# A change to a kernel

A Trainium2 kernel in raw Bass. Each change is traced through the code before it is run; then its result is given, and at the end why.

## The kernel

This version passes the check below. Parts that the changes do not touch are left out, as marked.

~~~python
from contextlib import ExitStack, contextmanager
import numpy as np
import concourse.bass as bass
from concourse import mybir
F32 = mybir.dt.float32
F16 = mybir.dt.float16
BF16 = mybir.dt.bfloat16
I32 = mybir.dt.int32
ALU = mybir.AluOpType
ACT = mybir.ActivationFunctionType
AX = mybir.AxisListType
ds = bass.ds
P = 128
D = 128
BIG = 3.0e38
LN_EPS = 1e-05
class Chain:
    def __init__(self, eng, sem, done=0):
        self.eng, self.sem, self.done, self.offset = eng, sem, done, 0
    def link(self, ins):
        ins.then_inc(self.sem, 1)
        self.done += 1
        self.eng.wait_ge(self.sem, self.offset + self.done)
    def mark(self, ins):
        ins.then_inc(self.sem, 1)
        self.done += 1
    def settle(self):
        self.eng.wait_ge(self.sem, self.offset + self.done)
    def enter(self, i, steps):
        self.offset, self.first, self.steps = i * steps, self.done, steps
# ... lines 31 to 33 left out
def flat(ap):
    return ap.rearrange("p a b -> p (a b)")
def over_last(ap, n):
    return ap.unsqueeze(2).to_broadcast([ap.shape[0], ap.shape[1], n])
def over_mid(ap, n):
    return ap.unsqueeze(1).to_broadcast([ap.shape[0], n, ap.shape[1]])
# ... lines 40 to 42 left out
def signal(nc, name):
    num = turn.pop(0)
    handle = nc.alloc_semaphore(name=name, num=num)
    yield handle
    nc.gpsimd.sem_clear(handle)
    nc.release_semaphore(handle)
    turn.append(num)
def free(eng, *sems, by=1):
    for sem in sems:
# ... lines 52 to 54 left out
        self.N, self.E = nodes, edges
        self.NT = -(-nodes // P)
        self.NP = self.NT * P
        self.EP = max(p for p in range(1, P + 1) if edges % p == 0 and (edges // p) % 4 == 0)
        self.ET = edges // self.EP
        most = (edges + self.NT * (P - 1)) // P
# ... lines 61 to 64 left out
        self.row = sb(f"{name}_row", [P, s.T], I32)
# ... lines 66 to 88 left out
        def _(dve):
            chain = Chain(dve, k.s_const)
            dve.wait_ge(k.s_iota, 4)
            chain.link(dve.tensor_scalar(k.upto[:, :], k.ident[:, :], 0.0, -1.0, ALU.is_le, ALU.mult))
            chain.link(dve.tensor_scalar(k.ident[:, :], k.ident[:, :], 0.0, None, ALU.is_equal))
            chain.link(dve.memset(k.ones16[:, :], 1.0))
            chain.link(dve.memset(k.zeros16[:, :], 0.0))
            chain.link(dve.memset(k.ones[:, :], 1.0))
def bucket_edges(nc, k, order, key_d, node_d, type_d, name, refine):
    s = k.s
    T, NT, EP, ET = s.T, s.NT, s.EP, s.ET
    CH = 500
    NCH = NT * ET // CH
    half = NCH // 4
# ... lines 103 to 105 left out
        def sb(n, shape, dt):
            return ctx.enter_context(nc.sbuf_tensor(f"{name}_{n}", shape, dt))
        def sem(n):
            return ctx.enter_context(signal(nc, f"{name}_{n}"))
# ... lines 110 to 113 left out
        low = sb("low", [EP, ET], I32)
        bucket = sb("bucket", [EP, ET], F16)
        U = sb("U", [EP, ET], F32)
        W = sb("W", [EP, ET], F32)
# ... lines 118 to 120 left out
        outer = ExitStack()
# ... lines 122 to 136 left out
            s_in = sem("s_in")
# ... lines 138 to 141 left out
            s_out = sem("s_out")
# ... lines 143 to 223 left out
        PER, SETS = 4, 4
# ... lines 225 to 229 left out
        s_w = [sem(f"s_w{h}") for h in range(SETS)]
# ... lines 231 to 308 left out
def sort_tiles(nc, k, order):
    s = k.s
    T = s.T
    B = -(-T // P)
# ... lines 313 to 315 left out
    with ExitStack() as ctx:
        def sb(n, shape, dt):
            return ctx.enter_context(nc.sbuf_tensor(f"st_{n}", shape, dt))
        def sem(n):
            return ctx.enter_context(signal(nc, f"st_{n}"))
# ... lines 321 to 333 left out
        s_d, s_key = sem("s_d"), sem("s_key")
        s_bc, s_less, s_rank, s_hot, s_mv, s_out = (pair_of(n) for n in (
            "s_bc", "s_less", "s_rank", "s_hot", "s_mv", "s_out"))
# ... lines 337 to 346 left out
        with nc.Block() as block:
            @block.vector
            def _(dve):
                c = Chain(dve, s_d)
                U, W = k.pair[:, :, 0], k.pair[:, :, 1]
# ... lines 352 to 367 left out
                def spread(i, h):
                    dve.wait_ge(s_rank[h], i + 2)
                    dve.wait_ge(s_mv[h], i + 1)
                    dve.tensor_tensor(hot[:, h, :, :], over_mid(k.iota[:, :], G),
                                      over_last(k.psum[:, 4 + h, 0:G], P), ALU.is_equal).then_inc(s_hot[h], 1)
# ... lines 373 to 429 left out
        s_tr, s_rows, s_flags, s_back, s_cuts, s_d2 = (
            sem(n) for n in ("s_tr", "s_rows", "s_flags", "s_back", "s_cuts", "s_d2"))
        s_wide, s_oh, s_w, s_ohs, s_ws = (pair_of(n) for n in ("s_wide", "s_oh", "s_w", "s_ohs", "s_ws"))
        rows = sb("rows", [P, B, P], F32)
# ... lines 434 to 510 left out
class Kit:
    def __init__(self, nc, ctx, s):
        self.s = s
        def sb(n, shape, dt):
            return ctx.enter_context(nc.sbuf_tensor(n, shape, dt))
        self.sb = sb
        self.iota = sb("iota", [P, P], F32)
        self.iota16 = sb("iota16", [P, s.T], F16)
        self.iota_p = sb("iota_p", [P, 1], F32)
        self.ident = sb("ident", [P, P], F32)
        self.upto = sb("upto", [P, P], F16)
        self.ones16 = sb("ones16", [P, P], F16)
        self.zeros16 = sb("zeros16", [P, P], F16)
        self.ones = sb("ones", [P, P], F32)
        self.psum = ctx.enter_context(nc.psum_tensor("psum", [P, 8, 512], F32))
# ... lines 526 to 535 left out
            def _(pe):
                for c in range(chunks):
                    if c >= 8:
                        pe.wait_ge(s_taken[c % 2], (c - 8) // 2 + 1)
                    produce(pe, c, c % 8).then_inc(s_full, 1)
            @block.scalar
            def _(act):
                for c in range(0, chunks, 2):
                    act.wait_ge(s_full, c + 1)
                    take(lambda dst, src: act.activation(dst, src, ACT.Copy), c, c % 8).then_inc(s_taken[0], 1)
            @block.vector
            def _(dve):
                for c in range(1, chunks, 2):
                    dve.wait_ge(s_full, c + 1)
                    take(lambda dst, src: dve.tensor_copy(dst, src), c, c % 8).then_inc(s_taken[1], 1)
def chunked(n, size):
    return [(a, min(size, n - a)) for a in range(0, n, size)]
def transpose_all(nc, k, name, src, dst):
    parts = chunked(k.s.NT, 4)
    def produce(pe, c, bank):
        a, n = parts[c]
        for j in range(n):
            last = pe.transpose(k.psum[:, bank, j * P:(j + 1) * P], src[:, a + j, :], k.ident[:, :])
        return last
    def take(copy, c, bank):
        a, n = parts[c]
        return copy(dst[:, a * P:(a + n) * P], k.psum[:, bank, 0:n * P])
    banked(nc, k, name, len(parts), produce, take)
# ... lines 564 to 571 left out
    def take(copy, c, bank):
        a, n = parts[c]
        return copy(flat(dst[:, a:a + n, :]), k.psum[:, bank, 0:n * P])
# ... lines 575 to 585 left out
    def take(copy, c, bank):
        a, n = parts[c]
        return copy(dst(a, n), k.psum[:, bank, 0:n * width].rearrange("p (a b) -> p a b", b=width))
    banked(nc, k, name, len(parts), produce, take)
def typed_linear(nc, k, name, x_t, w_d, out, silu=False):
# ... lines 591 to 596 left out
        s_w = ctx.enter_context(signal(nc, f"{name}_s_w"))
# ... lines 598 to 603 left out
            def _(sp):
                sp.dma_start(w[:, :, :], w_d.rearrange("t i o -> i t o")).then_inc(s_w, 16)
# ... lines 606 to 625 left out
            def _(act):
                act.wait_ge(s_mm, types)
                if silu:
                    act.activation(xm[:, 0, :], acc, ACT.Sigmoid).then_inc(s_sig, 1)
                else:
                    act.activation(out[:, :], acc, ACT.Copy)
def layer_norm(nc, k, name, x, gain=None, shift=None):
    s = k.s
    NT = s.NT
# ... lines 635 to 639 left out
        s_d = ctx.enter_context(signal(nc, f"{name}_s_d"))
# ... lines 641 to 659 left out
            def _(act):
                act.wait_ge(s_x, 1)
                act.activation(sq[:, :, :], x[:, :, :], ACT.Square).then_inc(s_a, 1)
                act.wait_ge(s_x, 2)
                act.activation(r[:, :], v[:, :], ACT.Sqrt).then_inc(s_a, 1)
GRP = 4
# ... lines 666 to 671 left out
def attend_rows(nc, k, name, order, rows, table, width, score, at, heads, queries, acc, peaks=None):
    s = k.s
    NT = s.NT
# ... lines 675 to 680 left out
    HW = hw + 1
    FW = heads * HW
    SLOTS = TG + 1
# ... lines 684 to 695 left out
    with ExitStack() as ctx:
        def sb(n, shape, dt):
            return ctx.enter_context(nc.sbuf_tensor(f"{name}_{n}", shape, dt))
        def sem(n):
            return ctx.enter_context(signal(nc, f"{name}_{n}"))
# ... lines 701 to 709 left out
        prod = sb("prod", [P, 2, GRP * qw], F32)
        scores = sb("scores", [P, 2, lanes], F32)
# ... lines 712 to 718 left out
        top = sb("top", [P, heads, SLOTS], F32)
# ... lines 720 to 724 left out
        peak = sb("peak", [P, GRP * heads], F32)
# ... lines 726 to 1152 left out
NEG_SLOPE = 0.2
def load_rows(nc, k, name, pairs, fill=()):
    with ExitStack() as ctx:
        s_in = ctx.enter_context(signal(nc, f"{name}_s_in"))
        with nc.Block() as block:
            @block.sync
            def _(sp):
                for dst, src in pairs:
                    sp.dma_start(dst, src).then_inc(s_in, 16)
                sp.wait_ge(s_in, 16 * len(pairs))
            @block.vector
            def _(dve):
                for where, value in fill:
                    dve.memset(where, value)
def row_bcast(vec):
    return vec.unsqueeze(0).to_broadcast([P, vec.shape[0]])
def steps(nc, name, body):
    with ExitStack() as ctx:
        s_d = ctx.enter_context(signal(nc, f"{name}_s_d"))
        with nc.Block() as block:
            @block.vector
            def _(dve):
                body(Chain(dve, s_d).link, dve)
def relation_weights(nc, k, name, w_d, pri_d, out, pri):
    heads, rels, hs = w_d.shape[0], w_d.shape[1], w_d.shape[2]
    with ExitStack() as ctx:
        s_z = ctx.enter_context(signal(nc, f"{name}_s_z"))
        s_in = ctx.enter_context(signal(nc, f"{name}_s_in"))
        s_d = ctx.enter_context(signal(nc, f"{name}_s_d"))
        n_in = 16 * heads * (2 if pri is not None else 1)
        with nc.Block() as block:
            @block.vector
            def _(dve):
                dve.memset(out[:, :, :], 0.0).then_inc(s_z, 1)
                if pri is not None:
                    c = Chain(dve, s_d)
                    dve.wait_ge(s_in, n_in)
                    c.link(dve.tensor_scalar(pri[:, :], pri[:, :], 1.0 / float(np.sqrt(hs)), None, ALU.mult))
                    c.link(dve.tensor_tensor(out[:, :, :], out[:, :, :], over_last(pri[:, :], D), ALU.mult))
            @block.sync
            def _(sp):
                sp.wait_ge(s_z, 1)
                for h in range(heads):
                    at = slice(h * hs, (h + 1) * hs)
# ... lines 1197 to 1200 left out
def relation_table(nc, k, name, k_t, v_t, wk, wv, table):
    s = k.s
    rels = wk.shape[1]
    half = rels // 2
    rows = table.rearrange("(n r) c -> n r c", r=rels)
# ... lines 1206 to 1231 left out
            def _(act):
                for j in range(s.NT):
                    empty(act, j, 0, lambda d, x: act.activation(d, x, ACT.Copy)).then_inc(s_a, 1)
            @block.vector
            def _(dve):
                for j in range(s.NT):
                    empty(dve, j, 1, lambda d, x: dve.tensor_copy(d, x)).then_inc(s_v, 1)
            @block.sync
            def _(sp):
                for j in range(s.NT):
                    sp.wait_ge(s_a, j + 1)
                    sp.wait_ge(s_v, j + 1)
                    sp.dma_start(rows[j * P:(j + 1) * P, :, :], out[:, j % 2, :, :]).then_inc(s_st[j % 2], 16)
                sp.wait_ge(s_st[0], 16 * ((s.NT + 1) // 2))
                sp.wait_ge(s_st[1], 16 * (s.NT // 2))
def store_table(nc, k, name, src, table, fill=()):
    load_rows(nc, k, name, [(table.rearrange("(t p) c -> p t c", p=P), src)], fill)
def graph_transformer(nc, k, l, X, order, W, table):
    s = k.s
    NT, NP = s.NT, s.NP
    heads, rels = W["pri"].shape[1], W["pri"].shape[2]
    FW = D + heads
    n = f"g{l}"
    with ExitStack() as outer:
        def sb(nm, shape, dt, where=outer):
            return where.enter_context(nc.sbuf_tensor(f"{n}_{nm}", shape, dt))
        acc = sb("acc", [P, NT * FW], F32)
        with ExitStack() as ctx:
            q3 = sb("q3", [P, 3, NP], BF16, ctx)
            with ExitStack() as c2:
                x_t = sb("x_t", [P, NP], F32, c2)
# ... lines 1263 to 1306 left out
                def _(act):
                    act.activation(sk[:, :], sk[:, :], ACT.Sigmoid).then_inc(s_sk, 1)
# ... lines 1309 to 1329 left out
def adjacency(nc, k, order, counts):
    s = k.s
    T, NT, NP = s.T, s.NT, s.NP
    RING, BATCH = 4, 16
    rows = counts.rearrange("(t p) c -> t p c", p=P)
    parts = columns_of(NP)
    half = 4 * 512
    acc = flat(k.psum[:, :, :])
    with ExitStack() as ctx:
        def sb(n, shape, dt):
            return ctx.enter_context(nc.sbuf_tensor(f"adj_{n}", shape, dt))
        def sem(n):
            return ctx.enter_context(signal(nc, f"adj_{n}"))
# ... lines 1343 to 1348 left out
        s_wide, s_hot, s_zero, s_tile, s_d = (sem(n) for n in ("s_wide", "s_hot", "s_zero", "s_tile", "s_d"))
# ... lines 1350 to 1353 left out
            def _(pool):
                pool.iota(wide[:, :], [[1, NP]], base=-(NP // 2), channel_multiplier=0,
                          allow_small_or_imprecise_dtypes=True).then_inc(s_wide, 1)
# ... lines 1357 to 1400 left out
            def _(sp):
                for j in range(NT):
                    for h in range(2):
                        sp.wait_ge(s_cum[h], j + 2)
                    sp.dma_start(rows[j], cum[:, j % 3, :]).then_inc(s_st[j % 3], 16)
                for h in range(3):
                    sp.wait_ge(s_st[h], 16 * ((NT + 2 - h) // 3))
def neighbours(nc, k, X, counts, adj_t, total, degree):
    s = k.s
    NT, NP = s.NT, s.NP
    RING = 3
    rows = counts.rearrange("(t p) c -> t p c", p=P)
# ... lines 1413 to 1415 left out
    before = {(side, j): i for i, (side, j, b, _, _) in reversed(list(enumerate(groups))) if b == sides[side][0][0]}
    WB = 4 * 512
    with ExitStack() as ctx:
        def sb(n, shape, dt):
            return ctx.enter_context(nc.sbuf_tensor(f"nb_{n}", shape, dt))
        def sem(n):
            return ctx.enter_context(signal(nc, f"nb_{n}"))
# ... lines 1423 to 1425 left out
        part = sb("part", [P, NT], F32)
        s_in = [sem(f"s_in{q}") for q in range(1 + RING)]
        s_st = [sem(f"s_st{h}") for h in range(2)]
        s_a, s_tr, s_act, s_total, s_d = (sem(n) for n in ("s_a", "s_tr", "s_act", "s_total", "s_d"))
        steps_of = [(side, j) for side in range(2) for j in range(NT)]
        def ends(i):
            side, j = steps_of[i]
            return before[side, j] + len(sides[side])
        def bank_of(g):
            side, _, b, _, _ = groups[g]
# ... lines 1436 to 1438 left out
        with nc.Block() as block:
            @block.sync
            def _(sp):
                def store(i):
                    side, j = steps_of[i]
                    at, n = sides[side][0][1], width(i)
# ... lines 1445 to 1448 left out
                for i, (side, j) in enumerate(steps_of):
                    at, n, q = sides[side][0][1], width(i), i % (RING + 1)
                    if i >= RING + 1:
                        sp.wait_ge(s_a, i - RING + 1)
                    sp.dma_start(cum[:, q, 0:n], rows[j][:, at:at + n]).then_inc(s_in[q], 16)
# ... lines 1454 to 1460 left out
            def _(dve):
                c = Chain(dve, s_d)
                c.link(dve.memset(degree[:, :], 0.0))
                def degrees(i):
                    side, j = steps_of[i]
                    at, n = sides[side][0][1] // P, width(i) // P
                    dve.wait_ge(s_act, ends(i))
                    c.link(dve.tensor_reduce(part[:, at:at + n], flip[:, i % 2, 0:n, :], AX.X, ALU.add))
                    c.link(dve.tensor_tensor(degree[:, at:at + n], degree[:, at:at + n], part[:, at:at + n], ALU.add))
                for i, (side, j) in enumerate(steps_of):
                    q, n = i % (RING + 1), width(i)
                    dve.wait_ge(s_in[q], 16 * (i // (RING + 1) + 1))
                    if i >= 2:
                        dve.wait_ge(s_tr, ends(i - 2))
                    if j == 0:
                        dve.tensor_copy(a[:, i % 2, 0:n], cum[:, q, 0:n]).then_inc(s_a, 1)
                    else:
                        dve.tensor_tensor(a[:, i % 2, 0:n], cum[:, q, 0:n], cum[:, (i - 1) % (RING + 1), 0:n],
                                          ALU.subtract).then_inc(s_a, 1)
# ... lines 1480 to 1486 left out
            def _(pe):
                for g, (side, j, b, at, n) in enumerate(groups):
# ... lines 1489 to 1495 left out
                    if j >= 1:
                        pe.wait_ge(s_act, g - len(sides[side]) + 1)
# ... lines 1498 to 1504 left out
            def _(act):
                for g, (side, j, b, at, n) in enumerate(groups):
                    i = side * NT + j
                    at -= sides[side][0][1]
                    if i >= 2 and g == before[side, j]:
                        act.wait_ge(s_st[i % 2], 16 * (i // 2))
                        act.wait_ge(s_d, 2 * (i - 1) + 1)
                    act.wait_ge(s_tr, g + 1)
                    act.activation(flip[:, i % 2, at // P:(at + n) // P, :],
                                   k.psum[:, bank_of(g), 0:n].rearrange("p (a b) -> p a b", b=P), ACT.Copy).then_inc(s_act, 1)
                    if g == before[1, 0] - 1:
                        act.activation(total[:, 0:WB], flat(k.psum[:, 0:4, :]), ACT.Copy).then_inc(s_total, 1)
def sage(nc, k, X, W, adj, adj_t):
    s = k.s
    NT = s.NT
    with ExitStack() as outer:
        def sb(nm, shape, dt, where=outer):
            return where.enter_context(nc.sbuf_tensor(f"sage_{nm}", shape, dt))
# ... lines 1523 to 1526 left out
        x_t = sb("x_t", [P, s.NP], F32)
# ... lines 1528 to 1530 left out
        bias = sb("bias", [P, 2, D], F32)
# ... lines 1532 to 1539 left out
        def finish(link, dve):
# ... lines 1541 to 1556 left out
class Stream:
    def __init__(self, nc, ctx, name, matrix, ring):
        self.rows = matrix.rearrange("(t p) c -> t p c", p=P)
        self.ring, self.asked, self.n = ring, 0, matrix.shape[0] // P
        self.parts = len(columns_of(matrix.shape[1]))
        self.buf = ctx.enter_context(nc.sbuf_tensor(f"{name}_buf", [P, ring, matrix.shape[1]], F32))
        self.s_in = [ctx.enter_context(signal(nc, f"{name}_in{q}")) for q in range(ring)]
        self.s_used = ctx.enter_context(signal(nc, f"{name}_used"))
    def ask(self, sp):
        g = self.asked
        self.asked += 1
        if g >= self.ring:
            sp.wait_ge(self.s_used, self.parts * (g - self.ring + 1))
        sp.dma_start(self.buf[:, g % self.ring, :], self.rows[g % self.n]).then_inc(self.s_in[g % self.ring], 16)
# ... lines 1571 to 1573 left out
        def _(sp):
            for q in range(stream.ring):
                stream.ask(sp)
def dense_sum(nc, k, name, r, rounds, M, stream, out_t):
    s = k.s
    NT, NP = s.NT, s.NP
    parts = columns_of(NP)
    done = len(parts) * ((r + 1) * NT - 1)
    with nc.Block() as block:
        @block.sync
        def _(sp):
            while stream.asked < min((r + 1) * NT + stream.ring, rounds * NT):
                stream.ask(sp)
        @block.tensor
        def _(pe):
            for j in range(NT):
                g = r * NT + j
                q = g % stream.ring
                pe.wait_ge(stream.s_in[q], 16 * (g // stream.ring + 1))
                for b, at, n in parts:
                    pe.matmul(k.psum[:, b, 0:n], M[:, j, :], stream.buf[:, q, at:at + n],
                              start=j == 0, stop=j == NT - 1).then_inc(stream.s_used, 1)
        @block.scalar
        def _(act):
            for b, at, n in parts:
                if b % 2 == 0:
                    act.wait_ge(stream.s_used, done + b + 1)
                    act.activation(out_t[:, at:at + n], k.psum[:, b, 0:n], ACT.Copy)
        @block.vector
        def _(dve):
            for b, at, n in parts:
                if b % 2 == 1:
                    dve.wait_ge(stream.s_used, done + b + 1)
                    dve.tensor_copy(out_t[:, at:at + n], k.psum[:, b, 0:n])
def gated_graph(nc, k, X, W, adj_t):
    s = k.s
    NT, NP = s.NT, s.NP
    rounds = W["weight"].shape[0]
    with ExitStack() as outer:
        def sb(nm, shape, dt, where=outer):
            return where.enter_context(nc.sbuf_tensor(f"ggn_{nm}", shape, dt))
# ... lines 1615 to 1617 left out
        bias = sb("bias", [P, 7, D], F32)
        H = sb("H", [P, NT, D], F32)
        h_t = sb("h_t", [P, NP], F32)
# ... lines 1621 to 1646 left out
def gru(nc, k, n, H, h_t, a_t, wt, bias):
    s = k.s
    parts = chunked(s.NT, 4)
    with ExitStack() as ctx:
        def sb(nm, shape, dt):
            return ctx.enter_context(nc.sbuf_tensor(f"{n}_{nm}", shape, dt))
        g = sb("gates", [P, 2, 4, 4, D], F32)
        t = sb("t", [P, 2, 4, D], F32)
        s_mm, s_g, s_rz, s_n, s_tanh, s_d = (ctx.enter_context(signal(nc, f"{n}_{x}"))
                                             for x in ("s_mm", "s_g", "s_rz", "s_n", "s_tanh", "s_d"))
        with nc.Block() as block:
            @block.tensor
            def _(pe):
                for c, (a, m) in enumerate(parts):
                    if c >= 2:
                        pe.wait_ge(s_g, c - 1)
                    for j in range(m):
                        bank = 4 * (c % 2) + j
# ... lines 1665 to 1671 left out
            def _(act):
                for c, (a, m) in enumerate(parts):
                    act.wait_ge(s_g, c + 1)
                    rz = g[:, c % 2, 0:m, 0:2, :]
                    act.activation(rz, rz, ACT.Sigmoid).then_inc(s_rz, 1)
                    act.wait_ge(s_n, c + 1)
                    act.activation(t[:, c % 2, 0:m, :], t[:, c % 2, 0:m, :], ACT.Tanh).then_inc(s_tanh, 1)
            @block.vector
            def _(dve):
                ch = Chain(dve, s_d)
                brow = bias[:, 0:3, :]
                for c, (a, m) in enumerate(parts):
# ... lines 1684 to 1693 left out
                    dve.tensor_tensor(tt, tt, g[:, c % 2, 0:m, 2, :], ALU.add).then_inc(s_n, 1)
# ... lines 1695 to 1699 left out
def gat(nc, k, n, in_t, ws, heads, width, att_src, att_dst, order, table, out):
    s = k.s
    NT = s.NT
    row = width + heads
    hw = width // heads
    with ExitStack() as outer:
        def sb(nm, shape, dt, where=outer):
            return where.enter_context(nc.sbuf_tensor(f"{n}_{nm}", shape, dt))
        peaks = sb("peaks", [P, NT * heads], F32)
        own = sb("own", [P, NT * heads], F32)
        to = sb("to", [P, NT, heads], F32)
        acc = sb("acc", [P, NT * row], F32)
        with ExitStack() as ctx:
            h = sb("h", [P, NT, row], F32, ctx)
            att = sb("att", [P, 2, width], F32, ctx)
            prod = sb("prod", [P, NT, width], F32, ctx)
# ... lines 1716 to 1729 left out
        with ExitStack() as ctx:
            to3 = sb("to3", [P, 3, NT * heads], BF16, ctx)
            rest = sb("rest", [P, NT * heads], F32, ctx)
            steps(nc, f"{n}_to3", lambda link, dve: split3_steps(
                link, dve, flat(to[:, :, :]), [to3[:, j, :] for j in range(3)], rest[:, :]))
            attend_rows(nc, k, f"{n}_e", order, order.node, table, row, "add", (0, width), heads, to3, acc[:, :], peaks[:, :])
        with ExitStack() as ctx:
            h = sb("h_again", [P, NT, width], F32, ctx)
            both = sb("both", [P, NT * heads], F32, ctx)
            den = sb("den", [P, NT * heads], F32, ctx)
            s_h, s_peak, s_exp, s_d = (ctx.enter_context(signal(nc, f"{n}_{x}")) for x in ("s_h", "s_peak", "s_exp", "s_d"))
            with nc.Block() as block:
                @block.sync
                def _(sp):
                    sp.dma_start(h[:, :, :], table.rearrange("(t p) c -> p t c", p=P)[:, :, 0:width]).then_inc(s_h, 16)
                @block.scalar
                def _(act):
                    act.wait_ge(s_peak, 1)
                    act.activation(peaks[:, :], peaks[:, :], ACT.Exp)
                    act.activation(own[:, :], own[:, :], ACT.Exp).then_inc(s_exp, 1)
                @block.vector
                def _(dve):
                    link = Chain(dve, s_d).link
                    link(dve.tensor_tensor(both[:, :], peaks[:, :], own[:, :], ALU.max))
                    dve.tensor_tensor(peaks[:, :], peaks[:, :], both[:, :], ALU.subtract)
                    dve.tensor_tensor(own[:, :], own[:, :], both[:, :], ALU.subtract).then_inc(s_peak, 1)
                    dve.wait_ge(s_exp, 1)
                    parts = acc[:, :].rearrange("p (t c) -> p t c", c=hw + 1)
                    link(dve.tensor_tensor(den[:, :].unsqueeze(2), parts[:, :, hw:hw + 1], peaks[:, :].unsqueeze(2), ALU.mult))
                    link(dve.tensor_tensor(den[:, :], den[:, :], own[:, :], ALU.add))
                    link(dve.reciprocal(den[:, :], den[:, :]))
                    dve.tensor_tensor(peaks[:, :], peaks[:, :], den[:, :], ALU.mult)
                    link(dve.tensor_tensor(own[:, :], own[:, :], den[:, :], ALU.mult))
                    mine = flat(h[:, :, :]).rearrange("p (t c) -> p t c", c=hw)
                    sums = flat(out[:, :, :]).rearrange("p (t c) -> p t c", c=hw)
                    dve.tensor_tensor(sums, parts[:, :, 0:hw], over_last(peaks[:, :], hw), ALU.mult)
# ... lines 1766 to 1817 stand in the diff
    full = s.N // P
    left = s.N - full * P
    with ExitStack() as ctx:
        raw_row = ctx.enter_context(nc.sbuf_tensor("raw_row", [P, s.N], I32))
        raw_col = ctx.enter_context(nc.sbuf_tensor("raw_col", [P, s.NT], I32))
        s_z = ctx.enter_context(signal(nc, "ln_s_z"))
        s_in = ctx.enter_context(signal(nc, "ln_s_in"))
        s_d = ctx.enter_context(signal(nc, "ln_s_d"))
        with nc.Block() as block:
            @block.vector
            def _(dve):
                link = Chain(dve, s_d).link
                dve.memset(X[:, full, :], 0.0)
                dve.memset(raw_col[:, :], -1)
                dve.memset(k.type_row[:, s.N:s.NP], -1.0).then_inc(s_z, 1)
                dve.wait_ge(s_in, 16 * 5)
                link(dve.tensor_copy(k.type_row[:, 0:s.N], raw_row[:, :]))
                link(dve.tensor_copy(k.type_col[:, :], raw_col[:, :]))
            @block.sync
            def _(sp):
                sp.wait_ge(s_z, 1)
                sp.dma_start(X[:, 0:full, :], x[0:full * P, :].rearrange("(t p) c -> p t c", p=P)).then_inc(s_in, 16)
                sp.dma_start(X[0:left, full, :], x[full * P:s.N, :]).then_inc(s_in, 16)
                sp.dma_start(raw_row[:, :], row_bcast(node_type)).then_inc(s_in, 16)
                with nc.allow_non_contiguous_dma("node types by column, once"):
                    sp.dma_start(raw_col[:, 0:full], node_type[0:full * P].rearrange("(t p) -> p t", p=P)).then_inc(s_in, 16)
                    sp.dma_start(raw_col[0:left, full:full + 1], node_type[full * P:s.N].unsqueeze(1)).then_inc(s_in, 16)
def store_nodes(nc, k, X, out):
    s = k.s
    full = s.N // P
    left = s.N - full * P
    with signal(nc, "s_out") as s_out, nc.Block() as block:
        @block.sync
        def _(sp):
            sp.dma_start(out[0:full * P, :].rearrange("(t p) c -> p t c", p=P), X[:, 0:full, :]).then_inc(s_out, 16)
            sp.dma_start(out[full * P:s.N, :], X[0:left, full, :]).then_inc(s_out, 16)
            sp.wait_ge(s_out, 32)
def group(arrays, prefix):
    return {n[len(prefix):]: a for n, a in arrays.items() if n.startswith(prefix)}
def gnn_program(nc, a, out):
    s = Shapes(a["x"].shape[0], a["src"].shape[0])
    turn[:] = range(FIRST_SEMAPHORE, LAST_SEMAPHORE + 1)
    def dram(n, shape):
        return nc.dram_tensor(n, shape, F32, kind="Internal").ap()
    w1 = group(a, "L0_gnn_")
    rels = w1["pri"].shape[2]
    gat_w = group(a, "L3_gnn_")
    heads, f1 = gat_w["att_src1"].shape[0], gat_w["W1"].shape[1]
    with ExitStack() as ctx:
        k = Kit(nc, ctx, s)
        k.type_col = k.sb("type_col", [P, s.NT], F32)
        X = k.sb("X", [P, s.NT, D], F32)
        by_dst = Edges(k.sb, nc, s, "by_dst", True)
        constants(nc, k)
        with nc.sbuf_tensor("pair", [P, s.T, 2], F16) as pair:
            k.pair = pair
            bucket_edges(nc, k, by_dst, a["dst"], a["src"], a["edge_type_8"], "bd", True)
            sort_tiles(nc, k, by_dst)
        adj, adj_t = dram("adjacency", [s.NP, s.NP]), dram("adjacency_t", [s.NP, s.NP])
        adjacency(nc, k, by_dst, adj)
        with nc.sbuf_tensor("type_row", [P, s.NP], F32) as type_row, nc.sbuf_tensor("X0", [P, s.NT, D], F32) as X0:
            k.type_row = type_row
            load_nodes(nc, k, a["x"], a["node_type_8"], X)
            steps(nc, "keep", lambda link, dve: link(dve.tensor_copy(X0[:, :, :], X[:, :, :])))
            table = dram("relation_table", [s.NP * rels, 2 * D])
            for l in range(w1["Wk"].shape[0]):
                graph_transformer(nc, k, l, X, by_dst, w1, table)
            with nc.sbuf_tensor("e_t", [P, s.NP], F32) as e_t, nc.sbuf_tensor("wff", [P, 2, D], F32) as wff:
                load_rows(nc, k, "ff_ld", [(wff[:, 0, :], w1["Wff"]), (wff[:, 1, :], row_bcast(w1["bff"]))])
                transpose_all(nc, k, "ff_t", X, e_t)
                linear(nc, k, "ff", [e_t], [wff[:, 0, :]], D, lambda t, m: X[:, t:t + m, :])
                def residual(link, dve):
                    link(dve.tensor_tensor(X[:, :, :], X[:, :, :], over_mid(wff[:, 1, :], s.NT), ALU.add))
                    link(dve.tensor_tensor(X[:, :, :], X[:, :, :], X0[:, :, :], ALU.add))
                steps(nc, "ff_r", residual)
# ... lines 1893 to 1900 stand in the diff
    from concourse.bass_utils import run_bass_kernel_spmd
    nc = bacc.Bacc("TRN2", target_bir_lowering=False, num_devices=1)
    arrays, aps = {}, {}
    for name, value in inputs.items():
        arrays[f"in_{name}"] = np.ascontiguousarray(value)
        aps[name] = nc.dram_tensor(f"in_{name}", arrays[f"in_{name}"].shape,
                                   mybir.dt.from_np(arrays[f"in_{name}"].dtype), kind="ExternalInput").ap()
    nodes, features = inputs["x"].shape
    out = nc.dram_tensor("out", [nodes, features], F32, kind="ExternalOutput").ap()
    gnn_program(nc, aps, out)
    result = run_bass_kernel_spmd(nc, [arrays], core_ids=[0])
    return result.results[0]["out"]
~~~

## The check

Each version is built for the chip and then run in the instruction-level simulator with its race detector on. The run must end, and the outputs must be finite and agree with the reference within bounds. A version can fail by a data race, a semaphore race, a deadlock, NaN or inf, wrong values, a read of memory that it has not written, or a refusal by the build. The simulator fills memory that was never written with NaN and refuses most reads of bytes that still belong to an earlier tile.

## Change 1, to the kernel above

~~~diff
--- before.py
+++ after.py
@@ -1766,52 +1766,278 @@
                     dve.wait_ge(s_h, 16)
                     link(dve.tensor_tensor(mine, mine, over_last(own[:, :], hw), ALU.mult))
                     link(dve.tensor_tensor(sums, sums, mine, ALU.add))
-def attention_network(nc, k, X, order, W, table1, table2):
+def dense_attention(nc, k, X, h, counts, bias_d):
+    s = k.s
+    NT, NP = s.NT, s.NP
+    PER = 5
+    B, WB, C = NT // PER, PER * P, D + 1
+    N = B * NT
+    RING, LOADS, BUF = 36, 8, 3
+    FOUND, ACROSS, BEST, SPREAD, TAKE = 18, 18, 20, 21, 22
+    rows = counts.rearrange("(t p) c -> t p c", p=P)
+    src, dst = h[:, :, 0], h[:, :, 1]
+    with ExitStack() as ctx:
+        def sb(n, shape, dt=F32):
+            return ctx.enter_context(nc.sbuf_tensor(f"gd_{n}", shape, dt))
+        def sem(n):
+            return ctx.enter_context(signal(nc, f"gd_{n}"))
+        ring = sb("ring", [P, RING, WB])
+        most = sb("most", [P, 2, WB])
+        row_a = sb("row_a", [P, 2, WB])
+        row_b = sb("row_b", [P, 2, WB])
+        low = sb("low", [P, BUF, WB])
+        power = sb("power", [P, BUF, WB])
+        grown = sb("grown", [P, BUF, WB])
+        w = sb("w", [P, BUF, WB])
+        bias = sb("bias", [P, D])
+        ends = sb("ends", [P, 2])
+        far = sb("far", [2, 1])
+        lim = sb("lim", [P, 2])
+        span = sb("span", [P, 2])
+        unit = sb("unit", [P, NT])
+        slow = sb("slow", [P, NT])
+        top = sb("top", [P, PER])
+        peak = sb("peak", [P, PER])
+        shift = sb("shift", [P, 2, PER])
+        part = sb("part", [P, PER])
+        s_in = [sem(f"s_in{q}") for q in range(LOADS)]
+        s_bias, s_ends, s_far, s_lim, s_slow, s_most, s_across, s_shift, s_rows, s_row, s_low, s_power, s_grown, s_w, \
+            s_out, s_free, s_d = (sem(n) for n in (
+                "s_bias", "s_ends", "s_far", "s_lim", "s_slow", "s_most", "s_across", "s_shift", "s_rows", "s_row",
+                "s_low", "s_power", "s_grown", "s_w", "s_out", "s_free", "s_d"))
+        def found(t):
+            return min(NT, -(-(t + 1) * NT // FOUND))
+        with nc.Block() as block:
+            @block.sync
+            def _(sp):
+                sp.dma_start(bias[:, :], row_bcast(bias_d)).then_inc(s_bias, 16)
+                for g in range(N):
+                    b, t = divmod(g, NT)
+                    if g >= LOADS:
+                        sp.wait_ge(s_in[g % LOADS], 16 * (g // LOADS))
+                    if g >= RING:
+                        sp.wait_ge(s_w, g - RING + 1)
+                    sp.dma_start(ring[:, g % RING, :], rows[t][:, b * WB:(b + 1) * WB]).then_inc(s_in[g % LOADS], 16)
+            @block.vector
+            def _(dve):
+                c = Chain(dve, s_d)
+                def find(b, t):
+                    g = b * NT + t
+                    slot, to = ring[:, g % RING, :], most[:, b % 2, :]
+                    dve.wait_ge(s_in[g % LOADS], 16 * (g // LOADS + 1))
+                    if t // PER == b:
+                        own = slot[:, (t % PER) * P:(t % PER + 1) * P]
+                        c.link(dve.tensor_tensor(own, own, k.ident[:, :], ALU.add))
+                    if t == 0:
+                        last = dve.tensor_scalar(to, slot, unit[:, t:t + 1], None, ALU.min)
+                    else:
+                        c.settle()
+                        last = dve.scalar_tensor_tensor(to, slot, unit[:, t:t + 1], to, ALU.min, ALU.max)
+                    if t < NT - 1:
+                        c.mark(last)
+                    else:
+                        last.then_inc(s_most, 1)
+                def shifts(b):
+                    mine = dst[:, b * PER:(b + 1) * PER]
+                    dve.wait_ge(s_across, b + 2)
+                    c.link(dve.tensor_reduce(top[:, :], flat(k.psum[:, 4:6, :])[:, 0:WB].rearrange("p (u c) -> p u c", c=P),
+                                             AX.X, ALU.max))
+                    c.link(dve.tensor_scalar(top[:, :], top[:, :], span[:, 0:1], lim[:, 1:2], ALU.mult, ALU.subtract))
+                    c.link(dve.tensor_tensor(top[:, :], top[:, :], mine, ALU.add))
+                    c.link(dve.scalar_tensor_tensor(peak[:, :], top[:, :], NEG_SLOPE, top[:, :], ALU.mult, ALU.max))
+                    dve.tensor_tensor(shift[:, 0, :], mine, peak[:, :], ALU.subtract).then_inc(s_shift, 1)
+                    dve.scalar_tensor_tensor(shift[:, 1, :], mine, NEG_SLOPE, peak[:, :], ALU.mult, ALU.subtract)\
+                        .then_inc(s_shift, 1)
+                def powers(g):
+                    b, t = divmod(g, NT)
+                    dve.wait_ge(s_low, g + 1)
+                    dve.wait_ge(s_row, 2 * b + 2)
+                    if g >= BUF:
+                        dve.wait_ge(s_grown, g - BUF + 1)
+                    dve.scalar_tensor_tensor(power[:, g % BUF, :], row_a[:, b % 2, :], h[:, t, 0:1], low[:, g % BUF, :],
+                                             ALU.add, ALU.max).then_inc(s_power, 1)
+                def weights(g):
+                    dve.wait_ge(s_grown, g + 1)
+                    if g >= BUF:
+                        dve.wait_ge(s_out, g - BUF + 1)
+                    dve.scalar_tensor_tensor(w[:, g % BUF, :], grown[:, g % BUF, :], BIG, ring[:, g % RING, :],
+                                             ALU.min, ALU.mult).then_inc(s_w, 1)
+                def divide(b):
+                    dve.wait_ge(s_out, (b + 1) * NT)
+                    for o, n in ((0, 3), (1, 2)):
+                        sums = k.psum[:, 2 * (b % 2) + o, 0:n * C].rearrange("p (u c) -> p u c", c=C)
+                        c.link(dve.reciprocal(part[:, 3 * o:3 * o + n].unsqueeze(2), sums[:, :, D:C]))
+                        for u in range(n):
+                            at = 3 * o + u
+                            last = dve.scalar_tensor_tensor(X[:, b * PER + at, :], sums[:, u, 0:D], part[:, at:at + 1],
+                                                            X[:, b * PER + at, :], ALU.mult, ALU.add)
+                    last.then_inc(s_free, 1)
+                c.link(dve.tensor_reduce(ends[:, 0:1], src, AX.X, ALU.max))
+                c.link(dve.tensor_reduce(ends[:, 1:2], src, AX.X, ALU.min))
+                dve.tensor_scalar(ends[:, 1:2], ends[:, 1:2], -1.0, None, ALU.mult).then_inc(s_ends, 1)
+                dve.tensor_scalar(slow[:, :], src, NEG_SLOPE, None, ALU.mult).then_inc(s_slow, 1)
+                dve.memset(h[:, :, D + 2:D + 3], 1.0).then_inc(s_slow, 1)
+                dve.wait_ge(s_across, 1)
+                dve.tensor_reduce(far[:, :], k.psum[0:2, 4, 0:P], AX.X, ALU.max).then_inc(s_far, 1)
+                dve.wait_ge(s_bias, 16)
+                c.link(dve.tensor_tensor(X[:, :, :], X[:, :, :], over_mid(bias[:, :], NT), ALU.add))
+                dve.wait_ge(s_lim, 1)
+                c.link(dve.tensor_copy(lim[:, :], k.psum[:, 5, 0:2]))
+                c.link(dve.tensor_tensor(span[:, 0:1], lim[:, 0:1], lim[:, 1:2], ALU.add))
+                c.link(dve.tensor_scalar(span[:, 0:1], span[:, 0:1], 1.0e-30, None, ALU.max))
+                c.link(dve.reciprocal(span[:, 1:2], span[:, 0:1]))
+                c.link(dve.tensor_scalar(unit[:, :], src, lim[:, 1:2], span[:, 1:2], ALU.add, ALU.mult))
+                c.link(dve.tensor_scalar(unit[:, :], unit[:, :], 1.0, None, ALU.min))
+                for t in range(NT):
+                    find(0, t)
+                shifts(0)
+                for b in range(B):
+                    for t in range(NT):
+                        g = b * NT + t
+                        powers(g)
+                        if b + 1 < B:
+                            for at in range(found(t - 1), found(t)):
+                                find(b + 1, at)
+                        if g >= 1:
+                            weights(g - 1)
+                        if t == 2 and b >= 1:
+                            divide(b - 1)
+                        if t == BEST and b + 1 < B:
+                            shifts(b + 1)
+                weights(N - 1)
+                divide(B - 1)
+            @block.tensor
+            def _(pe):
+                def across(b):
+                    pe.wait_ge(s_most, b + 1)
+                    if b >= 1:
+                        pe.wait_ge(s_row, 2 * b)
+                    for u in range(PER):
+                        last = pe.transpose(k.psum[:, 4 + u // 4, (u % 4) * P:(u % 4 + 1) * P],
+                                            most[:, b % 2, u * P:(u + 1) * P], k.ident[:, :])
+                    last.then_inc(s_across, 1)
+                def spread(b):
+                    pe.wait_ge(s_shift, 2 * b + 2)
+                    for side, bank in ((0, 6), (1, 4)):
+                        for u in range(PER):
+                            last = pe.matmul(k.psum[:, bank + u // 4, (u % 4) * P:(u % 4 + 1) * P],
+                                             shift[:, side, u:u + 1].to_broadcast([P, P]), k.ident[:, :],
+                                             start=True, stop=True)
+                    last.then_inc(s_rows, 1)
+                def clear(b):
+                    if b >= 2:
+                        pe.wait_ge(s_free, b - 1)
+                    for o in range(2):
+                        pe.matmul(k.psum[:, 2 * (b % 2) + o, 0:3 * C], k.zeros16[:, :], k.iota16[:, 0:3 * C],
+                                  start=True, stop=False, skip_group_check=True)
+                def product(g):
+                    b, t = divmod(g, NT)
+                    pe.wait_ge(s_w, g + 1)
+                    for u in range(PER):
+                        last = pe.matmul(k.psum[:, 2 * (b % 2) + u // 3, (u % 3) * C:(u % 3 + 1) * C],
+                                         w[:, g % BUF, u * P:(u + 1) * P], h[:, t, 2:D + 3],
+                                         start=False, stop=t == NT - 1, skip_group_check=True)
+                    last.then_inc(s_out, 1)
+                pe.wait_ge(s_ends, 1)
+                pe.transpose(k.psum[0:2, 4, 0:P], ends[:, :], k.ident[:, :]).then_inc(s_across, 1)
+                pe.wait_ge(s_far, 1)
+                pe.matmul(k.psum[:, 5, 0:2], far[:, :].to_broadcast([2, P]), k.ident[0:2, 0:2],
+                          start=True, stop=True).then_inc(s_lim, 1)
+                across(0)
+                spread(0)
+                pe.wait_ge(s_slow, 2)
+                for b in range(B):
+                    clear(b)
+                    for t in range(NT):
+                        if b + 1 < B and t == ACROSS:
+                            across(b + 1)
+                        if b + 1 < B and t == SPREAD:
+                            spread(b + 1)
+                        product(b * NT + t)
+            @block.scalar
+            def _(act):
+                def take(b):
+                    act.wait_ge(s_rows, b + 1)
+                    if b >= 2:
+                        act.wait_ge(s_power, (b - 1) * NT)
+                    for bank, row in ((6, row_a), (4, row_b)):
+                        act.activation(row[:, b % 2, :], flat(k.psum[:, bank:bank + 2, :])[:, 0:WB], ACT.Copy)\
+                            .then_inc(s_row, 1)
+                def lows(g):
+                    b, t = divmod(g, NT)
+                    act.wait_ge(s_row, 2 * b + 2)
+                    if g >= BUF:
+                        act.wait_ge(s_power, g - BUF + 1)
+                    act.activation(low[:, g % BUF, :], row_b[:, b % 2, :], ACT.Identity,
+                                   bias=slow[:, t:t + 1]).then_inc(s_low, 1)
+                def grow(g):
+                    act.wait_ge(s_power, g + 1)
+                    if g >= BUF:
+                        act.wait_ge(s_w, g - BUF + 1)
+                    act.activation(grown[:, g % BUF, :], power[:, g % BUF, :], ACT.Exp).then_inc(s_grown, 1)
+                act.wait_ge(s_slow, 1)
+                take(0)
+                lows(0)
+                lows(1)
+                for b in range(B):
+                    for t in range(NT):
+                        g = b * NT + t
+                        grow(g)
+                        if b + 1 < B and t == TAKE:
+                            take(b + 1)
+                        if g + 2 < N:
+                            lows(g + 2)
+def attention_network(nc, k, X, order, W, table1, adj_t):
     s = k.s
     NT, NP = s.NT, s.NP
     f1 = W["W1"].shape[1]
     with ExitStack() as outer:
-        def sb(nm, shape, dt, where=outer):
-            return where.enter_context(nc.sbuf_tensor(f"gat_{nm}", shape, dt))
-        wrow = sb("wrow", [P, 2, f1], F32)
-        o1 = sb("o1", [P, NT, f1], F32)
-        x_t = flat(o1[:, :, :])[:, 0:NP]
-        load_rows(nc, k, "gat_ld", [(wrow[:, 0, :], W["W1"])])
-        transpose_all(nc, k, "gat_xt", X, x_t)
-        gat(nc, k, "ga", [x_t], [wrow[:, 0, :]], W["att_src1"].shape[0], f1,
-            W["att_src1"].rearrange("h c -> (h c)"), W["att_dst1"].rearrange("h c -> (h c)"), order, table1, o1)
-        h_t = sb("h_t", [P, 2, NP], F32)
-        with ExitStack() as ctx:
-            b1 = sb("b1", [P, f1], F32, ctx)
-            neg = sb("neg", [P, NT, f1], F32, ctx)
-            load_rows(nc, k, "gat_lb", [(b1[:, :], row_bcast(W["b1"])),
-                                        (wrow[:, :, 0:D], W["W2"].rearrange("(a p) c -> p a c", p=P))])
-            s_n, s_e, s_d = (ctx.enter_context(signal(nc, f"gat_{x}")) for x in ("s_n", "s_e", "s_d"))
-            with nc.Block() as block:
-                @block.vector
-                def _(dve):
-                    link = Chain(dve, s_d).link
-                    link(dve.tensor_tensor(o1[:, :, :], o1[:, :, :], over_mid(b1[:, :], NT), ALU.add))
-                    dve.tensor_scalar(neg[:, :, :], o1[:, :, :], 0.0, None, ALU.min).then_inc(s_n, 1)
-                    link(dve.tensor_scalar(o1[:, :, :], o1[:, :, :], 0.0, None, ALU.max))
-                    dve.wait_ge(s_e, 1)
-                    link(dve.tensor_scalar(neg[:, :, :], neg[:, :, :], -1.0, None, ALU.add))
-                    link(dve.tensor_tensor(o1[:, :, :], o1[:, :, :], neg[:, :, :], ALU.add))
-                @block.scalar
-                def _(act):
-                    act.wait_ge(s_n, 1)
-                    act.activation(neg[:, :, :], neg[:, :, :], ACT.Exp).then_inc(s_e, 1)
-            for half in range(2):
-                transpose_all(nc, k, f"gat_ot{half}", o1[:, :, half * D:(half + 1) * D], h_t[:, half, :])
-        o2 = sb("o2", [P, NT, D], F32)
-        gat(nc, k, "gb", [h_t[:, 0, :], h_t[:, 1, :]], [wrow[:, 0, 0:D], wrow[:, 1, 0:D]], 1, D,
-            W["att_src2"].rearrange("h c -> (h c)"), W["att_dst2"].rearrange("h c -> (h c)"), order, table2, o2)
-        b2 = sb("b2", [P, D], F32)
-        load_rows(nc, k, "gat_lb2", [(b2[:, :], row_bcast(W["b2"]))])
-        def finish(link, dve):
-            link(dve.tensor_tensor(X[:, :, :], X[:, :, :], o2[:, :, :], ALU.add))
-            link(dve.tensor_tensor(X[:, :, :], X[:, :, :], over_mid(b2[:, :], NT), ALU.add))
-        steps(nc, "gat_fin", finish)
+        h2 = outer.enter_context(nc.sbuf_tensor("gat_h2", [P, NT, D + 3], F32))
+        with ExitStack() as inner:
+            def sb(nm, shape, dt, where=inner):
+                return where.enter_context(nc.sbuf_tensor(f"gat_{nm}", shape, dt))
+            wrow = sb("wrow", [P, f1], F32)
+            o1 = sb("o1", [P, NT, f1], F32)
+            x_t = flat(o1[:, :, :])[:, 0:NP]
+            load_rows(nc, k, "gat_ld", [(wrow[:, :], W["W1"])])
+            transpose_all(nc, k, "gat_xt", X, x_t)
+            gat(nc, k, "ga", [x_t], [wrow[:, :]], W["att_src1"].shape[0], f1,
+                W["att_src1"].rearrange("h c -> (h c)"), W["att_dst1"].rearrange("h c -> (h c)"), order, table1, o1)
+            w2 = sb("w2", [P, 2, D + 2], F32)
+            att = sb("att2", [P, 2, D], F32)
+            h_t = sb("h_t", [P, 2, NP], F32)
+            with ExitStack() as ctx:
+                b1 = sb("b1", [P, f1], F32, ctx)
+                neg = sb("neg", [P, NT, f1], F32, ctx)
+                prod = sb("prod2", [P, 2, D], F32, ctx)
+                with nc.allow_non_contiguous_dma("columns beside two scores"):
+                    load_rows(nc, k, "gat_lb", [(b1[:, :], row_bcast(W["b1"])),
+                                                (w2[:, :, 2:D + 2], W["W2"].rearrange("(a p) c -> p a c", p=P)),
+                                                (att[:, 0, :], row_bcast(W["att_src2"].rearrange("h c -> (h c)"))),
+                                                (att[:, 1, :], row_bcast(W["att_dst2"].rearrange("h c -> (h c)")))])
+                s_n, s_e, s_d = (ctx.enter_context(signal(nc, f"gat_{x}")) for x in ("s_n", "s_e", "s_d"))
+                with nc.Block() as block:
+                    @block.vector
+                    def _(dve):
+                        link = Chain(dve, s_d).link
+                        link(dve.tensor_tensor(o1[:, :, :], o1[:, :, :], over_mid(b1[:, :], NT), ALU.add))
+                        dve.tensor_scalar(neg[:, :, :], o1[:, :, :], 0.0, None, ALU.min).then_inc(s_n, 1)
+                        link(dve.tensor_scalar(o1[:, :, :], o1[:, :, :], 0.0, None, ALU.max))
+                        for side in range(2):
+                            link(dve.tensor_tensor(prod[:, :, :], w2[:, :, 2:D + 2], over_mid(att[:, side, :], 2), ALU.mult))
+                            link(dve.tensor_reduce(w2[:, :, side], prod[:, :, :], AX.X, ALU.add))
+                        dve.wait_ge(s_e, 1)
+                        link(dve.tensor_scalar(neg[:, :, :], neg[:, :, :], -1.0, None, ALU.add))
+                        link(dve.tensor_tensor(o1[:, :, :], o1[:, :, :], neg[:, :, :], ALU.add))
+                    @block.scalar
+                    def _(act):
+                        act.wait_ge(s_n, 1)
+                        act.activation(neg[:, :, :], neg[:, :, :], ACT.Exp).then_inc(s_e, 1)
+                for half in range(2):
+                    transpose_all(nc, k, f"gat_ot{half}", o1[:, :, half * D:(half + 1) * D], h_t[:, half, :])
+            linear(nc, k, "gat_h2", [h_t[:, 0, :], h_t[:, 1, :]], [w2[:, 0, :], w2[:, 1, :]], D + 2,
+                   lambda a, m: h2[:, a:a + m, 0:D + 2])
+        dense_attention(nc, k, X, h2, adj_t, W["b2"])
     layer_norm(nc, k, "gat_ln", X)
 def load_nodes(nc, k, x, node_type, X):
     s = k.s
@@ -1893,8 +2119,7 @@
         layer_norm(nc, k, "ff_ln", X)
         sage(nc, k, X, group(a, "L1_gnn_"), adj, adj_t)
         gated_graph(nc, k, X, group(a, "L2_gnn_"), adj_t)
-        attention_network(nc, k, X, by_dst, gat_w, dram("gat_table1", [s.NP, f1 + heads]),
-                          dram("gat_table2", [s.NP, D + 1]))
+        attention_network(nc, k, X, by_dst, gat_w, dram("gat_table1", [s.NP, f1 + heads]), adj_t)
         store_nodes(nc, k, X, out)
 def kernel(**inputs):
     import concourse.bacc as bacc
~~~

### Trace

1. Hunks in order.
- Hunk 1a adds `dense_attention`. SBUF: ring 36 slots, `most`/`row_a`/`row_b` two deep, `low`/`power`/`grown`/`w` three deep. PSUM: banks 0-3 sums, 4-5 maxima and row b, 6-7 row a. Semaphores: 8 load and 17 others.
- Hunk 1b rewrites `attention_network`. `h2` is [P, NT, D+3], and `w2`, `att2` and `prod2` are new. The second `gat` call and the `o2`/`b2` tail are gone, and `adj_t` replaces `table2`.
- Hunk 2 changes the call and drops `gat_table2`.

2. Sizes. `Shapes` is partly left out and no node count is printed. `CH = 500`, `NCH = NT*ET//CH` and `half = NCH//4` fit ET = 400 and NT = 25 (EP = 125, 50000 edges). Then B = 5, WB = 640, C = 129, N = 125. `most` in `Shapes` is (50000+25*127)//128 = 415, so `iota16[:, 0:387]` fits its width T. The constants 18, 20, 21 and 22 need NT above 22. The rest assumes 25.

3. Space. In bytes per partition: ring 92160, the three two-deep buffers 15360, the four three-deep buffers 30720, bias 512 and some hundreds more, about 139.5 KB. Adding `h2` 13100, X, X0 and `type_row` 38400 and the kit gives about 200 KB, below the roughly 208 KiB (212992 bytes) usable. In the `ga` phase `h2` adds 13100 and `wrow` halves. The total inside `attend_rows` cannot be formed from the printed lines.

4. Are all columns of `h2` written before they are read? `tensor_reduce(w2[:, :, side], prod...)` fills w2 columns 0 and 1, each linked. `load_rows` fills 2:130. `linear` writes `h2[:, a:a+m, 0:D+2]`, width 130, three tiles per bank (390 columns) if it chunks by bank; that line is left out. Column 130 comes from `dve.memset(h[:, :, D+2:D+3], 1.0).then_inc(s_slow, 1)`, and PE holds `wait_ge(s_slow, 2)` before its first product. `prod` is rewritten for side 1 only after a linked reduce. Every byte has a writer.

5. Start-up. The max goes to ends column 0 and minus the min to column 1. `s_ends` 1 lets PE transpose into bank 4, s_across 1. DVE reduces partitions 0:2 into `far`; PE waits `s_far`, then writes bank 5 with K = 2, M = 128, N = 2. DVE copies it under `s_lim`. Could `across(0)` overwrite bank 5 before the copy? It waits for s_most 1, which comes from `find(0, 24)`, after the linked copy. It cannot.

6. Load ring. Load g waits for `s_in[g % 8]` >= 16*(g//8), so only one load is in flight per semaphore, and a count of 16*(g//8+1) belongs to exactly load g. That respects the Trainium skill's DMA page on shared completion semaphores. Slot reuse: load 36 waits for s_w 1, after weights(0). The `find` reads of that slot precede weights(0) on DVE, which the skill calls strict FIFO.

7. Can find-ahead starve the ring? found(0) = 2, found(16) = 24, found(17) = 25. The furthest is at = 24 in step t = 17: lead 25+24-17 = 32. That load needs weights(g+32-36) = weights(g-4), while weights(g-2) is already issued. The last block, b = 4, finds nothing. Loads for g = 0..24 have no s_w wait. No cycle forms here.

8. `most`. The t = 0 instruction overwrites the slot and is marked; every later one calls `c.settle()` before reading `to`. Diagonal tiles link the ident add first. find(2, 0) rewrites slot 0 in block 1; across(0) was awaited by shifts(0). Marks and links share s_d, all from DVE in order, so no wait is met by the wrong increment.

9. Three-deep buffers at g = 3: lows waits for s_power 1, powers for s_grown 1, grow for s_w 1, weights for s_out 1. Each is the reader of g = 0. At g = 124, `g + 2 < N` stops lows, and weights(124) is issued after the loop.
 Progress: DVE in step g needs lows(g), which ACT issues after grow(g-2). Then weights(g-1) needs grow(g-1), whose input powers(g-1) is already issued. Both can proceed.

10. Block change, b = 0. The last find raises s_most to 2 in step 17. PE at t = 18 has passed product(17), whose weights come in DVE step 18, and raises s_across to 3. DVE in step 20 needs `s_across >= 3`. weights(19) just before needs s_out 17, product(16), already issued. s_shift reaches 4, PE at t = 21 spreads, s_rows is 2. ACT takes at t = 22 and lows(25) follows at t = 23 behind s_row 4. Could ACT at t = 22 block something PE needs? PE's spread before product(21) needs only the shifts from step 20. For b+1 = 2, take waits for s_power 25, already passed. For b = 4 nothing is asked.

11. Banks. across(b) waits for `s_row >= 2b`, so ACT has finished reading 4-7. DVE reads 4-5 in `shifts` and only then raises s_shift, after which spread writes 6-7 and 4-5. Products use 0-1 or 2-3. clear(2) waits for s_free 1, from divide(0) at block 1, t = 2. divide(0) waits for s_out 25, and product(24) follows weights(24) in block 1's t = 0. While divide reads banks 0-1, PE writes 2-3. No bank is shared by two engines unordered.

12. Accumulation. `clear` writes zeros over 387 columns with start, setting the written bits; products use start=False and add. This is the skill's "first_mm on the first matmul issued there only" idiom. Five u slices lie at disjoint columns, 3 in the first bank and 2 in the second. iota16 is finite, so zero times it is 0.

13. `shift` reuse: shifts(1) overwrites it after s_across 3, and across(1) is behind spread(0) on in-order PE. `row_a` slot 0 for b = 2 waits for s_power 25, all powers of block 0. The `row_b` readers, the lows of block 0, are covered by the same wait, since powers(24) had waited for s_low 25.

14. Values. unit = (src-min)/span lies in [0,1]; min(count, unit) is 0 without an edge; the max over tiles and then over transposed partitions gives the best source. `top*span - lim1` restores it. Rounding moves only the shift, which cancels in the ratio. power = max(src+dst, 0.2(src+dst)) - peak. exp of a non-edge is capped by BIG and multiplied by 0. The self edge is the ident addition, as `own` was. `dense_sum` uses adj_t rows as sources and columns as targets, which matches `w` stationary and `h` moving. X gets the bias once, linked, then sums*part. An overflow of exp on a non-edge would need a score gap above 88, unlikely for these sizes.

15. Operand legality. `scalar_tensor_tensor` in `divide` has one PSUM input and one SBUF input; `shifts` reads PSUM alone. The transpose of [P,2] lands on partitions 0:2. A stationary operand with step 0 is used in `spread` and `lim`; the Trainium skill does not say whether that is barred, and only dim 0 needs a row step, which the broadcast keeps.

16. Weighing. No unordered access, cycle or value fault was found under NT = 25. The riskiest new access is the reuse of ring slots under find-ahead, closed by `sp.wait_ge(s_w, g - RING + 1)` with lead 32 against a limit of 34. Remaining doubts are `ga`-phase space and the unprinted sizes. The forecast is a pass.

Verdict before the run: it passes the check (chance of passing: 83 in 100).

### Result

The version passed the check. It also gave the right result on a Trainium2 chip.

## Why change 1 passed

A near version failed with a data race:

~~~text
PsumBankConflict: PSUM bank conflict (core 0): PE WRITE(psum) and the earlier DVE READ(psum) both use PSUM bank 4, partitions 0-31, and nothing orders them: the earlier instruction is DVE instruction #6865 and engine PE is only synchronized with DVE instructions through #6864.
Prior Instruction I-29811 : DVE TensorReduce wait:S[gd_s_across]>=1 out=[dt.float32@gd_top_set:[[5, 128], [1, 5]]] in=[dt.float32@psum_set+2048:[[4096, 128], [128, 5], [1, 128]]] op=AluOpType.max axis=AxisListType.X  update:S[gd_s_d]++1
[cut]
~~~

From that version to this one:

~~~diff
--- before.py
+++ after.py
@@ -1840,5 +1840,5 @@
                 def shifts(b):
                     mine = dst[:, b * PER:(b + 1) * PER]
-                    dve.wait_ge(s_across, b + 1)
+                    dve.wait_ge(s_across, b + 2)
                     c.link(dve.tensor_reduce(top[:, :], flat(k.psum[:, 4:6, :])[:, 0:WB].rearrange("p (u c) -> p u c", c=P),
                                              AX.X, ALU.max))
~~~

The weak place is the first block's maxima. PE raises `s_across` once for the small start-up transpose, `pe.transpose(k.psum[0:2, 4, 0:P], ends[:, :], k.ident[:, :]).then_inc(s_across, 1)`, before any `across(b)`. So `across(0)` brings the count to 2 and `across(1)` to 3. `dve.wait_ge(s_across, b + 2)` in `shifts(b)` therefore asks for exactly the transposes that fill banks 4 and 5.

With `b + 1`, `shifts(0)` waits for 1, a value DVE had already seen before reducing into `far`. The message shows that wait, `S[gd_s_across]>=1`, on the `TensorReduce` I-29811, DVE #6865, which reads from `psum_set+2048`, bank 4. PE is synchronized with DVE only through #6864. That fits `pe.wait_ge(s_most, b + 1)`, raised by the last `find`. The PE write is likely a transpose of `across(0)`; the message does not print it. Nothing orders the two.

The return direction is held by `s_shift` before `spread` and by `pe.wait_ge(s_row, 2 * b)` before a later `across`.

The rule, in the message and on the Trainium skill's PSUM page, is that PE and DVE may not touch one bank and quadrant unordered. The near version on a chip: not run.

The trace in hindsight. The forecast was right. Step 10 decided the synchronization by counting `s_across` to 3 for `shifts(1)`, with step 5 supplying the start-up increment. For `shifts(0)` the required 2 was never counted; step 8 only states that `across(0)` "was awaited by shifts(0)", and step 16 names the ring as the riskiest access instead.

Step 3 is false: "X, X0 and `type_row` 38400". The call of `attention_network` stands outside the `with` that holds X0 and `type_row`, so only X, 12800 bytes at NT = 25, is live.

Steps 2, 4 and 12 rest on left-out lines: the sizes, the body of `linear`, and the width and contents of `iota16`. The pass settles the build's doubts on `ga`-phase space and the step-0 stationary operand.

To carry over. When a new phase reuses one semaphore for a start-up step and for a per-block step, count the start-up increment into every block's wait, beginning with block 0, and check the PSUM bank in both directions.
